# A change to a kernel

A Trainium2 kernel in Tile for eight cores. Each change is traced through the code before it is run; then its result is given, and at the end why.

## The inputs

From the reference program:

~~~python
kernel_name = 'mk_adaln_d1_jaxref_r8_401119'
_drawn_inputs = setup_float32
def setup_float32(seed: int=0):
    np.random.seed(seed)
    _w = jnp.asarray
    def _L0_attn_setup():
        import jax, jax.numpy as jnp
        import numpy as np
        B, SQ, H = (2, 256, 256)
        NH = 16
        HN = H // NH
        key = jax.random.key(0)
        ks = jax.random.split(key, 6)
        query = jax.random.normal(ks[0], (B, SQ, H), dtype=jnp.float32)
        k_in = jax.random.normal(ks[1], (B, SQ, H), dtype=jnp.float32)
        v_in = jax.random.normal(ks[2], (B, SQ, H), dtype=jnp.float32)
        Wqkv = jax.random.normal(ks[3], (3 * H, H), dtype=jnp.float32) * (1.0 / np.sqrt(H))
        Wproj = jax.random.normal(ks[4], (H, H), dtype=jnp.float32) * (1.0 / np.sqrt(H))
        bproj = jnp.zeros((H,), dtype=jnp.float32)
        return {'query': query, 'key': k_in, 'value': v_in, 'Wqkv': Wqkv, 'Wproj': Wproj, 'bproj': bproj}
    _L0_attn_in = _L0_attn_setup()
    def _L0_ffn_setup():
        import jax, jax.numpy as jnp
        import numpy as np
        TOP_K = 2
        key = jax.random.key(0)
        ks = jax.random.split(key, 4)
        G, S, F, E, H = (4, 256, 256, 8, 256)
        return {'x': jax.random.normal(ks[0], (G, S, F), dtype=jnp.float32), 'router_logits': jax.random.normal(ks[1], (F, E), dtype=jnp.float32) * 0.02, 'gating_einsum': jax.random.normal(ks[2], (E, 2, H, F), dtype=jnp.float32) * 0.02, 'linear': jax.random.normal(ks[3], (E, H, F), dtype=jnp.float32) * 0.02, 'per_expert_scale': jnp.ones((E,), dtype=jnp.float32), 'router_scale': jnp.ones((F,), dtype=jnp.float32)}
    _L0_ffn_in = _L0_ffn_setup()
    _L0_c = _w((lambda *s: np.random.randn(*s).astype(np.float32) * 0.05)(4, 256))
    _L0_wmod = _w((lambda *s: np.random.randn(*s).astype(np.float32) * 0.05)(256, 6 * 256) * 256 ** (-0.5))
    _d = {'L0_attn_query': _L0_attn_in['query'], 'L0_attn_key': _L0_attn_in['key'], 'L0_attn_value': _L0_attn_in['value'], 'L0_attn_Wqkv': _L0_attn_in['Wqkv'], 'L0_attn_Wproj': _L0_attn_in['Wproj'], 'L0_attn_bproj': _L0_attn_in['bproj'], 'L0_ffn_router_logits': _L0_ffn_in['router_logits'], 'L0_ffn_gating_einsum': _L0_ffn_in['gating_einsum'], 'L0_ffn_linear': _L0_ffn_in['linear'], 'L0_ffn_per_expert_scale': _L0_ffn_in['per_expert_scale'], 'L0_ffn_router_scale': _L0_ffn_in['router_scale'], 'L0_c': _L0_c, 'L0_wmod': _L0_wmod}
    _x0 = _d['L0_attn_query']
    _d['L0_attn_query'] = jax.random.normal(jax.random.fold_in(jax.random.key(0), 1), (4, 512, 256), dtype=_x0.dtype)
    del _x0
    return _d
def setup_float32(seed=0):
    import zlib
    import numpy as np
    out = dict(_drawn_inputs(seed))
    spreads = {'L0_attn_bproj': (0.0, 0.326),
     'L0_ffn_per_expert_scale': (1.0, 0.6),
     'L0_ffn_router_scale': (1.0, 0.6)}
    factors = {'L0_ffn_router_logits': 8.0, 'L0_ffn_gating_einsum': 8.0, 'L0_ffn_linear': 8.0}
    for name, (base, spread) in spreads.items():
        noise = np.random.default_rng([zlib.crc32(name.encode()), seed]).standard_normal(out[name].shape)
        drawn = base * np.exp(spread * noise) if base else spread * noise
        out[name] = jnp.asarray(drawn.astype(out[name].dtype))
    for name, factor in factors.items():
        out[name] = (out[name] * factor).astype(out[name].dtype)
    return out
def setup_inputs():
    return {k: jnp.asarray(v).astype(jnp.bfloat16) for k, v in setup_float32(0).items()}
~~~

## The kernel

This version passes the check below. Lines that stand in the diff are not repeated here, as marked.

~~~python
import concourse.bass as bass
import concourse.tile as tile
from concourse import mybir
from concourse.masks import make_identity
from concourse.replica_groups import get_cc_xor_peer_info
BF = mybir.dt.bfloat16
F32 = mybir.dt.float32
U32 = mybir.dt.uint32
# ... lines 9 to 14 stand in the diff
    base = arm.logical - arm.logical % 8
    total = 0
    for r in range(1, 8):
        p = get_cc_xor_peer_info(base + r, r, node_id_4=arm.node_id_4)
        total += bin(p.peer_dma_mask).count("1")
    return total
def kernel(tc, ins, outs):
    nc = tc.nc
    with (
        tc.sbuf_pool(name="sb", bufs=1) as sb,
        tc.sbuf_pool(name="wk", bufs=2) as wk,
        tc.psum_pool(name="psS", bufs=2) as psS,
        tc.psum_pool(name="psT", bufs=2) as psT,
        tc.psum_pool(name="psC", bufs=2) as psC,
        tc.manual_schedule(),
    ):
        _body(tc, nc, ins, outs, sb, wk, psS, psT, psC)
# ... lines 32 to 41 stand in the diff
    c4 = T("c4", [4, 256], BF)
    S.dma_start(out=c4[:], in_=ins["L0_c"][:, :])
    load_x(0)
    wm = T("wm", [128, 2, 1536], BF)
    wmod = ins["L0_wmod"].rearrange("(c p) n -> p c n", p=128)
    xT = T("xT", [128, 4, 2, 512], BF)
    def load_xT(b):
# ... lines 49 to 68 stand in the diff
    load_x(3)
    load_xT(3)
    SY.dma_start(out=wm[:, :, 512:1536], in_=wmod[:, :, 512:1536])
    xo = T("xo", [128, 2, 256], BF)
    SY.dma_start(
        out=xo[:],
        in_=x[bass.ds(bq, 1), bass.ds(half * 256, 256), :].rearrange("o (t p) f -> p (o t) f", p=128),
    )
    wp = T("wp", [128, 2, 256], BF)
    SY.dma_start(out=wp[:], in_=ins["L0_attn_Wproj"].rearrange("(c p) n -> p c n", p=128))
    wg = T("wg", [128, 8, 2, 512], BF)
    wl = T("wl", [128, 8, 2, 256], BF)
    ge = ins["L0_ffn_gating_einsum"].rearrange("e g h f -> e (g h) f")
    for e in range(8):
        SY.dma_start_transpose(out=wg[:, e, :, :], in_=ge[e])
    for j in range(2):
        SY.dma_start(out=wl[:, 4 * j : 4 * j + 4], in_=ins["L0_ffn_linear"][4 * j : 4 * j + 4].rearrange("e (c p) f -> p e c f", p=128))
    ident = T("ident", [128, 128], BF)
    make_identity(nc, ident[:])
    wT = T("wT", [128, 2, 384], BF)
    V.memset(wT[:], 0.0)
    cen = T("cen", [128, 2, 256], BF)
    V.memset(cen[:], -1.0 / 256)
    for c in range(2):
        V.tensor_tensor(cen[:, c, 128 * c : 128 * c + 128], ident[:], cen[:, c, 128 * c : 128 * c + 128], ALU.add)
    Vs = T("Vs", [128, 4, 4, 4, 17], BF)
    V.memset(Vs[:], 1.0)
    ones = T("ones", [128, 128], BF)
    V.memset(ones[:], 1.0)
    eps5 = T("eps5", [128, 1])
    V.memset(eps5[:], 1e-5)
    onesf = T("onesf", [128, 128])
    G.memset(onesf[:], 1.0)
    econst = T("econst", [128, 1])
    G.memset(econst[:], E_)
    mhalf = T("mhalf", [128, 4])
    G.memset(mhalf[:], -0.5)
    iota8 = T("iota8", [128, 8])
    G.iota(iota8[:], [[1, 8]], channel_multiplier=0, allow_small_or_imprecise_dtypes=True)
    bp = T("bp", [128, 2, 1], BF)
    bpb = T("bpb", [128, 256], BF)
    rl = T("rl", [128, 2, 8], BF)
    rs = T("rs", [128, 2, 1], BF)
    pes = T("pes", [128, 8], BF)
    with nc.allow_non_contiguous_dma(reason="tiny vectors"):
        G.dma_start(out=rs[:], in_=ins["L0_ffn_router_scale"].rearrange("(c p o) -> p c o", p=128, o=1))
        G.dma_start(out=rl[:], in_=ins["L0_ffn_router_logits"].rearrange("(c p) e -> p c e", p=128))
# ... lines 116 to 126 stand in the diff
    def stats(b, ts=range(4)):
        for t in ts:
            V.bn_stats(st[b][:, t, :], xs[:, b, t, :])
    def rst(b, act):
        for t in range(4):
            V.bn_aggr(mv[b][:, t, :], st[b][:, t, :])
        if act:
            S.activation(rstd[b][:, :, 0], mv[b][:, :, 1], AF.Ln, bias=eps5[:])
            S.activation(rsb[b][:], rstd[b][:, :, 0], AF.Exp, scale=-0.5)
            S.activation(rstd[b][:, :, 0], rstd[b][:, :, 0], AF.Exp, scale=-0.5)
        else:
            V.tensor_scalar(rstd[b][:, :, 0], mv[b][:, :, 1], 1e-5, None, ALU.add)
# ... lines 139 to 153 stand in the diff
        if eng is S:
            S.copy(Wb[:, b], pwb[:, :, 0:320])
# ... lines 156 to 179 stand in the diff
    pcf = pc[:].rearrange("p c k -> p (c k)")
    S.activation(ec[:], pcf, AF.Exp, scale=-1.0)
    V.tensor_scalar(ec[:], ec[:], 1e30, 1.0, ALU.min, ALU.add)
    V.reciprocal(ec[:], ec[:])
    sc = T("sc", [128, 8])
    V.tensor_tensor(sc[:], ec[:], pcf, ALU.mult)
    schl = T("schl", [128, 2, 2, 4], BF)
    scv = sc[:].rearrange("p (c k) -> p c k", c=2)
    V.tensor_copy(schl[:, :, 0, :], scv)
# ... lines 189 to 195 stand in the diff
    sa = T("modA", [128, 4, 4])
    V.tensor_copy(sa[:], pm[:, :, 4:8])
    V.tensor_tensor(sa[:], sa[:], pm[:, :, 0:4], ALU.add)
    ca1 = T("ca1", [128, 2, 4])
# ... lines 200 to 206 stand in the diff
    for j, k in enumerate((1, 0)):
        S.copy(wT[:, :, 128 * j : 128 * j + 128].rearrange("p c (i d) -> p c i d", i=4)[:, :, :, 0:16], pw[:, k].rearrange("p c (i d) -> p c i d", i=4))
    S.copy(wT[:, :, 256:384].rearrange("p c (j v) -> p c j v", j=2), pw[:, 2].unsqueeze(2).to_broadcast([128, 2, 2, 64]))
# ... lines 210 to 216 stand in the diff
        P.matmul(pqb[:, 4:8], wT[:, c, 256:384], sab[:, c, :], start=(c == 0), stop=(c == 1))
    qb = T("qb", [128, 4])
    vb = T("vb", [128, 2, 1])
    S.copy(qb[:], pqb[:, 0:4])
    for j in range(2):
        S.copy(vb[64 * j : 64 * j + 64, :, 0], pqb[64 * j : 64 * j + 64, 4:8].rearrange("p (c j) -> p c j", j=2)[:, :, j])
    qkv_q(0)
    wmodb(1, S)
    stats(1)
    rst(1, False)
    units = [(0, 0), (0, 1), (1, 0), (1, 1), (2, 0), (3, 0), (2, 1), (3, 1)]
    PTs = {}
    pctx = {}
# ... lines 230 to 237 stand in the diff
                P.matmul(
                    ps[:, h, 128 * kc : 128 * kc + 128],
                    KT[32 * i : 32 * i + 16, b, 128 * kc : 128 * kc + 128],
                    QT[32 * i : 32 * i + 16, b, 128 * qt : 128 * qt + 128],
                    start=True, stop=True,
                )
        S.activation(PTs[k][:, 2 * hp : 2 * hp + 2].rearrange("p h k q -> p h (k q)"), ps[:], AF.Exp, scale=0.25)
# ... lines 245 to 261 stand in the diff
        V.tensor_scalar(tmp, g, 0.0, 0.5, ALU.is_ge, ALU.subtract)
        V.tensor_scalar(o, g, -1.0, None, ALU.mult)
        V.tensor_tensor(o, o, g, ALU.max)
        V.scalar_tensor_tensor(o, o, 0.25, tmp, ALU.max, ALU.mult)
    modB = T("modB", [128, 8, 1])
    ga = T("ga", [128, 2, 1])
    gtmp = T("gtmp", [128, 2, 1])
    cb1 = T("cb1", [128, 2, 1])
    sbm = modB
    gab = T("gab", [128, 256])
    gbb = T("gbb", [128, 256])
    gt1 = T("gt1", [128, 256])
# ... lines 274 to 280 stand in the diff
        V.tensor_copy(modB[:], pm2[:, :, 1:2])
        V.tensor_tensor(modB[:], modB[:], pm2[:, :, 0:1], ALU.add)
        clampsign(ga[:], modB[:, 0:2, :], gtmp[:])
        G.tensor_scalar(cb1[:], modB[:, 4:6, :], 1.0, None, ALU.add)
# ... lines 285 to 291 stand in the diff
                P.matmul(pgb[:], schl[:, c, hl, bass.ds(pbq, 1)].to_broadcast([128, 128]), wm[:, c, col : col + 256], start=(n == 0), stop=(n == 3))
                n += 1
        clampsign(o, pgb[:], gt1[:])
# ... lines 295 to 301 stand in the diff
        V.tensor_tensor(WpT[:, :, 0:256], pwp[:], gab[:].unsqueeze(1).to_broadcast([128, 2, 256]), ALU.mult)
        G.tensor_tensor(bgab[:], bpb[:], gab[:], ALU.mult)
        for t in range(2):
            G.tensor_tensor(xob[:, t], bgab[:], xo[:, t], ALU.add)
    rsl = T("rsl", [128, 2, 1])
    RA = T("RA", [128, 2, 16])
    R0 = T("R0", [128, 2, 8])
    R1 = T("R1", [128, 2, 8])
    R1h = T("R1h", [128, 2, 2, 8], BF)
    R2 = T("R2", [128, 2, 8])
    R2h = T("R2h", [128, 2, 2, 8], BF)
    RB = T("RB", [128, 2, 8])
    prs = T("prs", [128, 16])
    xoT = T("xoT", [128, 2, 256], BF)
    xr = T("xr", [128, 2, 8])
    pesf = T("pesf", [128, 8])
    def prepC():
        G.tensor_scalar(rsl[:], rs[:], 1.0 / 16, None, ALU.mult)
        for c in range(2):
            G.tensor_scalar(R0[:, c], rl[:, c], rsl[:, c], None, ALU.mult)
# ... lines 322 to 328 stand in the diff
        V.scalar_tensor_tensor(R1[:], prs[:, 0:8].unsqueeze(1).to_broadcast([128, 2, 8]), -1.0 / 256, RA[:, :, 0:8], ALU.mult, ALU.add)
        G.tensor_copy(R1h[:, :, 0, :], R1[:])
        G.tensor_tensor(R1h[:, :, 1, :], R1[:], R1h[:, :, 0, :], ALU.subtract)
        for c in range(2):
            G.tensor_scalar(R2[:, c], R1[:, c], ga[:, c], None, ALU.mult)
# ... lines 334 to 346 stand in the diff
                for hl in range(2):
                    P.matmul(prw[:, c, :], wp[:, fc, 128 * c : 128 * c + 128], R2h[:, fc, hl, :], start=(n == 0), stop=(n == 3))
                    n += 1
        for t in range(2):
            for c in range(2):
                P.matmul(prw[:, 2 + t, :], onesf[:], RB[:, c], start=(c == 0), stop=False)
            n = 0
            for c in range(2):
                for hl in range(2):
                    P.matmul(prw[:, 2 + t, :], xoT[:, c, 128 * t : 128 * t + 128], R1h[:, c, hl, :], start=False, stop=(n == 3))
                    n += 1
        V.tensor_copy(WpT[:, :, 256:264], prw[:, 0:2])
        V.tensor_tensor(WpT[:, :, 264:272], prw[:, 0:2], WpT[:, :, 256:264], ALU.subtract)
        V.tensor_copy(xr[:], prw[:, 2:4])
    x2 = T("x2", [128, 2, 256])
    h2T = T("h2T", [128, 2, 2, 128], BF)
# ... lines 363 to 371 stand in the diff
        st2, mv2, ve, r2 = W1("st2", n=6), W1("mv2", n=2), W1("ve"), W1("r2")
        V.bn_stats(st2[:], x2[:, qt])
        V.bn_aggr(mv2[:], st2[:])
        V.tensor_scalar(ve[:], mv2[:, 1:2], 1e-5, None, ALU.add)
        G.tensor_tensor(r2[:], ve[:], mhalf[:, 0:1], ALU.pow)
        lg = W1("lg", n=8)
        V.tensor_tensor(lg[:], py[:, 256:264], xr[:, qt], ALU.add)
# ... lines 379 to 385 stand in the diff
            S.activation(h2T[:, qt, 0, :], pt[:, 0, :], AF.Identity, bias=sbm[:, 2], scale=cb1[:, 0])
        else:
            V.tensor_scalar(h2T[:, qt, 0, :], pt[:, 0, :], cb1[:, 0], sbm[:, 2], ALU.mult, ALU.add)
        V.tensor_scalar(h2T[:, qt, 1, :], pt[:, 1, :], cb1[:, 1], sbm[:, 3], ALU.mult, ALU.add)
        ch[qt] = (lg, r2)
    def chain_b(qt):
        lg, r2 = ch[qt]
        V.scalar_tensor_tensor(lg[:], lg[:], r2[:], prs[:, 8:16], ALU.mult, ALU.add)
        m8, i8, i8f = W1("m8", n=8), W1("i8", U32, 8), W1("i8f", n=2)
        hsq = W1("hsq", BF, 256)
# ... lines 396 to 402 stand in the diff
        ms, rr, dl, ee, w1, w2 = W1("ms"), W1("rr"), W1("dl"), W1("ee"), W1("w1"), W1("w2")
        V.tensor_scalar(ms[:], pss[:, 0:1], 1.0 / 256, 1e-6, ALU.mult, ALU.add)
        G.tensor_tensor(rr[:], ms[:], mhalf[:, 0:1], ALU.pow)
        A, B = W1("A", n=8), W1("B", n=8)
        V.scalar_tensor_tensor(A[:], iota8[:], i8f[:, 0:1], pesf[:], ALU.is_equal, ALU.mult)
        V.scalar_tensor_tensor(B[:], iota8[:], i8f[:, 1:2], pesf[:], ALU.is_equal, ALU.mult)
        ch[qt] = (m8, rr, dl, ee, w1, w2, A, B)
    def chain_c(qt):
        m8, rr, dl, ee, w1, w2, A, B = ch[qt]
        V.tensor_scalar(dl[:], m8[:, 1:2], m8[:, 0:1], rr[:], ALU.subtract, ALU.mult)
        G.tensor_tensor(ee[:], econst[:], dl[:], ALU.pow)
    def chain_d(qt):
        m8, rr, dl, ee, w1, w2, A, B = ch[qt]
        V.tensor_scalar(w1[:], ee[:], 1.0, None, ALU.add)
        V.reciprocal(w1[:], w1[:])
        V.tensor_tensor(w2[:], w1[:], ee[:], ALU.mult)
        V.tensor_scalar(A[:], A[:], w1[:], None, ALU.mult)
# ... lines 420 to 448 stand in the diff
            for c in range(2):
                k = ep * 4 + e1 * 2 + c
                P.matmul(pas[qt][:], a2[:, e1, c, :], wl[:, 2 * ep + e1, c, :], start=(k == 0), stop=(k == 15))
    def fin(qt):
        yo = W1("yo", n=256)
        V.scalar_tensor_tensor(yo[:], pas[qt][:], 2.0, gbb[:], ALU.mult, ALU.mult)
# ... lines 455 to 460 stand in the diff
            for arm in tc.SwitchCoreId([mybir.EngineType.Pool], n=128):
# ... lines 462 to 473 stand in the diff
    score(0, 0)
    score(0, 1)
    bc(1)
    score(1, 0)
    qkv_k(1)
    qkv_q(1)
    score(1, 1)
    pv(0)
    wmodb(2, V)
    stats(2)
    rst(2, False)
    score(2, 0)
    pv(1)
    bc(2)
    score(2, 1)
    qkv_k(2)
    qkv_q(2)
    wmodb(3, V)
    stats(3)
    rst(3, False)
    score(3, 0)
    prepA()
    pv(2)
    score(3, 1)
    bc(3)
    score(4, 0)
    pv(3)
    qkv_k(3)
    qkv_q(3)
    score(4, 1)
    gate_bc(gab[:], 512)
    G.tensor_scalar(gab[:], gab[:], 2.0, None, ALU.mult)
    prepB()
    score(5, 0)
    pv(4)
    prepC()
    score(5, 1)
    ctxfin(0, 0)
    prepD()
    score(6, 0)
    pv(5)
    ctxfin(0, 1)
    score(6, 1)
    chain_a(0, False)
    gate_bc(gbb[:], 1280)
    score(7, 0)
    pv(6)
    ctxfin(1, 0)
    for q in range(2):
# ... lines 523 to 529 stand in the diff
    chain_c(0)
    gate(0, 1)
    chain_a(1, True)
    chain_d(0)
    lin(0, 0)
    gate(0, 2)
    lin(0, 1)
    chain_b(1)
    gate(0, 3)
    chain_c(1)
    lin(0, 2)
    lin(0, 3)
    gate(1, 0)
    fin(0)
    chain_d(1)
    send(0)
    gate(1, 1)
    lin(1, 0)
    gate(1, 2)
    lin(1, 1)
    gate(1, 3)
    lin(1, 2)
# ... lines 552 to 554 stand in the diff
~~~

## The check

Each version is built for the chip and then run in the instruction-level simulator with its race detector on. The run must end, and the outputs must be finite and agree with the reference within bounds. A version can fail by a data race, a semaphore race, a deadlock, NaN or inf, wrong values, a read of memory that it has not written, or a refusal by the build. The simulator fills memory that was never written with NaN and refuses most reads of bytes that still belong to an earlier tile. Tile gives a tile its slot at its first write; tiles of one tag take their slots in the order in which the code first writes them, while other ready work may be reordered; a deadlock over slots is found when the kernel is built. The race detector takes semaphore waits and drains, with what follows from them, as order. Queue order serves between TensorE's matmuls and transposes, except in the row-tile case below; on another engine it does not order a compute instruction's write after an earlier compute instruction's read, whatever the distance. It also counts as data races, when nothing orders them, two engines on one PSUM bank and 32-partition quadrant, reads included; two matmuls from different row tiles of one tiling mode into one bank and quadrant; and two Pool instructions in which different Q7 cores both read or both write the same 16 partitions, the cores being counted from each operand's start partition. A wait on an engine's compute instruction covers its earlier compute instructions. Most reads of SBUF or PSUM bytes last written under another tensor's name are refused, padding included.

## Change 1, to the kernel above

~~~diff
--- before.py
+++ after.py
@@ -9,6 +9,206 @@
 ALU = mybir.AluOpType
 AF = mybir.ActivationFunctionType
 E_ = 2.718281828459045
+class _Op:
+    __slots__ = ("eng", "fn", "dur", "lat", "reads", "writes", "dma", "preds", "succs", "level", "idx", "start", "end")
+class _Plan:
+    def __init__(self):
+        self.ops, self.tags, self.of_tile = [], {}, {}
+        self.last_pe = None
+    def tile(self, pool, shape, dt, name, tag=None, bufs=2, own=False):
+        lst = self.tags.setdefault((id(pool), tag or name), [[], 0])
+        if len(lst[0]) < bufs:
+            nm = f"{tag or name}_{len(lst[0])}"
+            if tag in ("T", "C"):
+                t = pool.tile([128, 512], F32, name=nm, tag=nm, bufs=1)
+            else:
+                t = pool.tile(shape, dt, name=nm, tag=nm, bufs=1)
+            lst[0].append(t)
+        t = lst[0][lst[1] % bufs]
+        lst[1] += 1
+        if tag not in ("T", "C"):
+            return t
+        n = 1
+        for d in shape[1:]:
+            n *= d
+        v = t[:, 0:n] if dt == F32 else t[:, 0 : (n + 1) // 2].bitcast(dt)
+        v = v[:, 0:n]
+        if len(shape) == 3:
+            v = v.rearrange("p (a b) -> p a b", a=shape[1])
+        elif len(shape) == 4:
+            v = v.rearrange("p (a b c) -> p a b c", a=shape[1], b=shape[2])
+        return v
+    @staticmethod
+    def region(a):
+        dims = list(a.ap)
+        pstride, pn = dims[0]
+        if not isinstance(a.offset, int):
+            return (a.name, 0, 128, 0, 1 << 30)
+        p0 = a.offset // pstride if pstride else 0
+        f0 = a.offset - p0 * pstride
+        span = sum(s * (n - 1) for s, n in dims[1:]) + 1
+        esz = 4 if a.dtype in (F32, U32) else 2
+        return (a.name, p0, p0 + pn, f0 * esz, (f0 + span) * esz)
+    @staticmethod
+    def hit(x, y):
+        return x[0] == y[0] and x[1] < y[2] and y[1] < x[2] and x[3] < y[4] and y[3] < x[4]
+    def add(self, eng, fn, dur, lat, reads, writes, dma=None):
+        o = _Op()
+        o.eng, o.fn, o.dur, o.lat, o.dma = eng, fn, dur, lat, dma
+        o.reads, o.writes = reads, writes
+        o.preds, o.succs, o.idx = {}, [], len(self.ops)
+        self.ops.append(o)
+        return o
+    def engine(self, nc_eng, name):
+        plan = self
+        class E:
+            def __getattr__(self, m):
+                def call(*a, **k):
+                    plan.record(nc_eng, name, m, a, k)
+                return call
+        return E()
+    def record(self, nc_eng, eng, m, a, k):
+        aps = [v for v in list(a) + list(k.values()) if hasattr(v, "ap") and hasattr(v, "offset")]
+        out = k["out"] if "out" in k else a[0]
+        ins_ = [v for v in aps if v is not out]
+        onchip = [v for v in ins_ if str(v.space).find("DRAM") < 0]
+        writes = [self.region(out)] if str(out.space).find("DRAM") < 0 else []
+        reads = [self.region(v) for v in onchip]
+        if m == "matmul" and not k.get("start", True):
+            reads += writes
+        n = 1
+        for d in out.shape[1:]:
+            n *= d
+        psum = any("PS" in str(v.space).upper() for v in aps)
+        f32 = any(v.dtype in (F32, U32) for v in aps if v.shape[1:] and v.shape[-1] > 1)
+        nptr = sum(1 for v in ins_ if v.free_size() == 1)
+        dma = None
+        if "dma" in m:
+            size = n * out.shape[0] * 2
+            dma = max(size / 345e3, 0.02) if "transpose" not in m else size / 292e3
+            dur, lat = 0.45, 0.9
+            if eng == "Pool":
+                dur = 0.6
+        elif eng == "PE":
+            cols = n
+            kk = ins_[0].shape[0]
+            dur = max(cols / 2.0e3, 0.03)
+            if kk <= 32 and m == "matmul":
+                dur *= 0.5
+            if ins_[0].dtype == F32:
+                dur *= 4
+            lat = 0.26
+        elif eng == "ACT":
+            dur, lat = (61 + n if psum else 112 + n) / 1.2e3 + 0.09 * nptr, 0.28
+            if m == "preload_act_table_set":
+                dur = 1.283
+        elif eng == "DVE":
+            if m == "reciprocal":
+                cyc = 62 + 6.2 * n
+            elif psum or f32 or "scalar_tensor" in m or m.startswith("bn"):
+                cyc = 64 + n
+            elif m in ("tensor_scalar", "tensor_copy", "memset"):
+                cyc = 66 + n / 4
+            else:
+                cyc = 66 + n / 2
+            if m == "bn_stats":
+                cyc = 66 + ins_[0].free_size()
+            dur, lat = cyc / 960 + 0.04 * nptr, 0.2
+        else:
+            if k.get("op", a[-1] if a else None) == ALU.pow:
+                dur = 0.37 + 0.137 * n
+            elif m == "memset":
+                dur = n / 1180
+            elif m == "tensor_scalar":
+                dur = 0.1 + n * 0.0028 + 0.09 * nptr
+            else:
+                dur = 0.12 + n * 0.0021
+            lat = 0.2
+        fn = lambda: getattr(nc_eng, m)(*a, **k)
+        if m == "matmul":
+            if not k.get("start", True) and self.last_pe is not None and self.last_pe.writes == writes:
+                q, f0 = self.last_pe, self.last_pe.fn
+                q.fn = lambda: (f0(), fn())
+                q.dur += dur
+                q.reads += reads
+                return
+        o = self.add(eng, fn, dur, lat, reads, writes, dma)
+        if eng == "PE":
+            self.last_pe = o
+    def build(self):
+        last_w, touched = {}, {}
+        for o in self.ops:
+            names = {r[0] for r in o.reads + o.writes}
+            for nme in names:
+                info = self.of_tile.get(nme)
+                if info and nme not in touched:
+                    lst, j, bufs = info
+                    if j >= bufs:
+                        for q in touched.get(lst[j - bufs], []):
+                            o.preds[q.idx] = min(o.preds.get(q.idx, 9), q.lat)
+            for kind, regs in (("r", o.reads), ("w", o.writes)):
+                for r in regs:
+                    for q in touched.get(r[0], []):
+                        if q is o:
+                            continue
+                        raw = any(self.hit(r, w) for w in q.writes)
+                        war = kind == "w" and any(self.hit(r, w) for w in q.reads)
+                        if raw or war:
+                            o.preds[q.idx] = max(o.preds.get(q.idx, 0), q.lat if raw else 0.08)
+            for nme in names:
+                touched.setdefault(nme, []).append(o)
+        for o in self.ops:
+            for i, l in list(o.preds.items()):
+                q = self.ops[i]
+                if q.eng == o.eng and q.dma is None:
+                    o.preds[i] = 0.0 if o.eng == "PE" else min(l, 0.09)
+                q.succs.append(o)
+        for o in reversed(self.ops):
+            o.level = o.dur + (o.dma or 0) + max((o_s.level + o_s.preds[o.idx] for o_s in o.succs), default=0.0)
+    def issue(self, strict=()):
+        self.build()
+        free, dma_free = {}, 0.0
+        todo = list(self.ops)
+        npred = {o.idx: len(o.preds) for o in todo}
+        ready = [o for o in todo if not npred[o.idx]]
+        est = {o.idx: 0.0 for o in ready}
+        ptr = {e: [o for o in todo if o.eng == e] for e in strict}
+        order = []
+        while ready:
+            best = None
+            engs = {}
+            for o in ready:
+                if o.eng in ptr and ptr[o.eng][0] is not o:
+                    continue
+                engs.setdefault(o.eng, []).append(o)
+            for e, lst in engs.items():
+                f = free.get(e, 0.0)
+                t = max(f, min(est[o.idx] for o in lst))
+                cand = max((o for o in lst if est[o.idx] <= t + 0.03), key=lambda o: (o.level, -o.idx))
+                s = max(f, est[cand.idx])
+                if best is None or s < best[0]:
+                    best = (s, cand)
+            s, o = best
+            ready.remove(o)
+            if o.eng in ptr:
+                ptr[o.eng].pop(0)
+            o.start = s
+            free[o.eng] = s + o.dur
+            o.end = s + o.dur
+            if o.dma is not None:
+                b = max(o.end + 0.65, dma_free)
+                dma_free = b + o.dma
+                o.end = dma_free
+            order.append(o)
+            for q in o.succs:
+                est[q.idx] = max(est.get(q.idx, 0.0), o.end + q.preds[o.idx])
+                npred[q.idx] -= 1
+                if not npred[q.idx]:
+                    ready.append(q)
+        assert len(order) == len(self.ops)
+        for o in order:
+            o.fn()
+        return order
 def input_shard_spec():
     return {}
 def _peer_total(arm):
@@ -32,10 +232,15 @@
 def _body(tc, nc, ins, outs, sb, wk, psS, psT, psC):
     out = outs[0]
     x = ins["L0_attn_query"]
-    V, S, P, G, SY = nc.vector, nc.scalar, nc.tensor, nc.gpsimd, nc.sync
+    plan = _Plan()
+    V, S, P, G, SY = (plan.engine(e, n) for e, n in ((nc.vector, "DVE"), (nc.scalar, "ACT"), (nc.tensor, "PE"), (nc.gpsimd, "Pool"), (nc.sync, "SP")))
+    nc.scalar.preload_act_table_set("natural_log_exp_and_others")
+    apid = nc.scalar.partition_id()
+    pid = nc.sync.partition_id()
+    ppid = nc.tensor.partition_id()
+    vpid = nc.vector.partition_id()
     def T(name, shape, dt=F32):
         return sb.tile(shape, dt, name=name)
-    S.preload_act_table_set("natural_log_exp_and_others")
     xs = T("xs", [128, 4, 4, 256], BF)
     def load_x(b):
         SY.dma_start(out=xs[:, b], in_=x[b].rearrange("(t p) f -> p t f", p=128))
@@ -49,20 +254,16 @@
         SY.dma_start_transpose(out=xT[:, b], in_=x[b])
     wq = T("wq", [64, 3, 256], BF)
     wqv = ins["L0_attn_Wqkv"].rearrange("(i b c d) f -> b i d c f", i=4, b=4, c=3, d=16)
-    apid = S.partition_id()
     for i in range(4):
         S.dma_start(out=wq[16 * i : 16 * i + 16], in_=wqv[bass.ds(apid // 2, 1), i].rearrange("o d c f -> (o d) c f"))
     SY.dma_start(out=wm[:, :, 0:512], in_=wmod[:, :, 0:512])
     load_xT(0)
     load_x(1)
     load_xT(1)
-    pid = SY.partition_id()
     bq = pid // 2
     half = pid % 2
-    ppid = P.partition_id()
     poff = (ppid % 2) * 256
     pbq = ppid // 2
-    vpid = V.partition_id()
     voff = (vpid % 2) * 256
     load_x(2)
     load_xT(2)
@@ -116,11 +317,11 @@
         G.dma_start(out=bp[:], in_=ins["L0_attn_bproj"].rearrange("(c p o) -> p c o", p=128, o=1))
         G.dma_start(out=bpb[:], in_=ins["L0_attn_bproj"][:].partition_broadcast(128))
         G.dma_start(out=pes[:], in_=ins["L0_ffn_per_expert_scale"][:].partition_broadcast(128))
-    st = [wk.tile([128, 4, 6], F32, name="st", bufs=4) for _ in range(4)]
-    mv = [wk.tile([128, 4, 2], F32, name="mv", bufs=4) for _ in range(4)]
-    rstd = [wk.tile([128, 4, 1], F32, name="rstd", bufs=4) for _ in range(4)]
-    rsb = [wk.tile([128, 4], BF, name="rsb", bufs=4) for _ in range(4)]
-    rbc = [wk.tile([128, 512], BF, name="rbc", bufs=4) for _ in range(4)]
+    st = [plan.tile(wk, [128, 4, 6], F32, "st", bufs=4, own=True) for _ in range(4)]
+    mv = [plan.tile(wk, [128, 4, 2], F32, "mv", bufs=4, own=True) for _ in range(4)]
+    rstd = [plan.tile(wk, [128, 4, 1], F32, "rstd", bufs=4, own=True) for _ in range(4)]
+    rsb = [plan.tile(wk, [128, 4], BF, "rsb", bufs=4, own=True) for _ in range(4)]
+    rbc = [plan.tile(wk, [128, 512], BF, "rbc", bufs=4, own=True) for _ in range(4)]
     Wb = T("Wb", [128, 4, 2, 320], BF)
     KT = T("KT", [128, 4, 512], BF)
     QT = T("QT", [128, 4, 256], BF)
@@ -139,15 +340,15 @@
             G.tensor_tensor(rstd[b][:, :, 0], rstd[b][:, :, 0], mhalf[:], ALU.pow)
             G.tensor_copy(rsb[b][:], rstd[b][:, :, 0])
     def bc(b):
-        pb = psT.tile([128, 512], BF, name="prb", tag="T")
+        pb = plan.tile(psT, [128, 512], BF, "prb", "T")
         for t in range(4):
             P.transpose(pb[:, 128 * t : 128 * t + 128], rsb[b][:, t : t + 1].to_broadcast([128, 128]), ident[:])
         V.tensor_copy(rbc[b][:], pb[:])
     def wmodb(b, eng):
-        cab = wk.tile([128, 2, 256], BF, name="cab")
+        cab = plan.tile(wk, [128, 2, 256], BF, "cab")
         for c in range(2):
             V.tensor_scalar(cab[:, c], cen[:, c], ca1[:, c, b : b + 1], None, ALU.mult)
-        pwb = psS.tile([128, 2, 512], F32, name="pwb", tag="S")
+        pwb = plan.tile(psS, [128, 2, 512], F32, "pwb", "S")
         for m in range(2):
             for c in range(2):
                 P.matmul(pwb[:, m, 0:320], cab[:, c, 128 * m : 128 * m + 128], wT[:, c, 0:320], start=(c == 0), stop=(c == 1))
@@ -156,24 +357,24 @@
         else:
             V.tensor_copy(Wb[:, b], pwb[:, :, 0:320])
     def qkv_k(b):
-        pk = psT.tile([128, 512], F32, name="pk", tag="T")
+        pk = plan.tile(psT, [128, 512], F32, "pk", "T")
         for c in range(2):
             P.matmul(pk[:], Wb[:, b, c, 0:128], xT[:, b, c, :], start=(c == 0), stop=(c == 1))
         V.tensor_tensor(KT[:, b, :], pk[:], rbc[b][:], ALU.mult)
     def qkv_q(b):
-        pq = psT.tile([128, 512], F32, name="pq", tag="T")
+        pq = plan.tile(psT, [128, 512], F32, "pq", "T")
         for c in range(2):
             P.matmul(pq[:, 0:256], Wb[:, b, c, 128:256], xT[:, b, c, bass.ds(poff, 256)], start=(c == 0), stop=(c == 1))
         for t in range(4):
             for c in range(2):
                 P.matmul(pq[:, 256 + 64 * t : 320 + 64 * t], xT[:, b, c, 128 * t : 128 * t + 128], Wb[:, b, c, 256:320], start=(c == 0), stop=(c == 1))
-        q0 = wk.tile([128, 256], BF, name="q0")
+        q0 = plan.tile(wk, [128, 256], BF, "q0")
         V.tensor_tensor(q0[:], pq[:, 0:256], rbc[b][:, bass.ds(voff, 256)], ALU.mult)
         V.tensor_scalar(QT[:, b, :], q0[:], qb[:, b : b + 1], None, ALU.add)
         V.tensor_tensor(Vs[:, b, :, :, 0:16].rearrange("p t i d -> p t i d"), pq[:, 256:512].rearrange("p (t i d) -> p t i d", t=4, i=4),
                         rstd[b][:].unsqueeze(3).to_broadcast([128, 4, 4, 16]), ALU.mult)
     stats(0, [0, 1])
-    pc = psT.tile([128, 2, 4], BF, name="pc", tag="T")
+    pc = plan.tile(psT, [128, 2, 4], BF, "pc", "T")
     for c in range(2):
         P.transpose(pc[:, c, :], c4[:, 128 * c : 128 * c + 128], ident[0:4, 0:4])
     ec = T("ec", [128, 8])
@@ -189,7 +390,7 @@
     V.tensor_tensor(schl[:, :, 1, :], scv, schl[:, :, 0, :], ALU.subtract)
     stats(0, [2, 3])
     rst(0, True)
-    pm = psT.tile([128, 4, 8], F32, name="pm", tag="T")
+    pm = plan.tile(psT, [128, 4, 8], F32, "pm", "T")
     for j in range(4):
         for c in range(2):
             P.matmul(pm[:, j, :], wm[:, c, 128 * j : 128 * j + 128], schl[:, c].rearrange("p h k -> p (h k)"), start=(c == 0), stop=(c == 1))
@@ -200,7 +401,7 @@
     V.tensor_scalar(ca1[:], sa[:, 2:4, :], 1.0, None, ALU.add)
     sab = T("sab", [128, 2, 4], BF)
     G.tensor_copy(sab[:], sa[:, 0:2, :])
-    pw = psC.tile([128, 3, 2, 64], BF, name="pw", tag="C")
+    pw = plan.tile(psC, [128, 3, 2, 64], BF, "pw", "C")
     for k in range(3):
         for c in range(2):
             P.transpose(pw[:, k, c, :], wq[:, k, 128 * c : 128 * c + 128], ident[0:64, 0:64])
@@ -210,7 +411,7 @@
     wmodb(0, S)
     bc(0)
     qkv_k(0)
-    pqb = psC.tile([128, 8], F32, name="pqb", tag="C")
+    pqb = plan.tile(psC, [128, 8], F32, "pqb", "C")
     for c in range(2):
         P.matmul(pqb[:, 0:4], wT[:, c, 128:256], sab[:, c, :], start=(c == 0), stop=(c == 1))
     for c in range(2):
@@ -230,8 +431,8 @@
     def score(k, hp):
         b, qt = units[k]
         if hp == 0:
-            PTs[k] = wk.tile([128, 4, 4, 128], BF, name="PT", bufs=3)
-        ps = psS.tile([128, 2, 512], F32, name="ps", tag="S")
+            PTs[k] = plan.tile(wk, [128, 4, 4, 128], BF, "PT", bufs=3, own=True)
+        ps = plan.tile(psS, [128, 2, 512], F32, "ps", "S")
         for kc in range(4):
             for h in range(2):
                 i = 2 * hp + h
@@ -245,17 +446,17 @@
     def pv(k):
         b, qt = units[k]
         if qt not in pctx:
-            pctx[qt] = psC.tile([128, 16, 17], F32, name="pctx", tag="C")
+            pctx[qt] = plan.tile(psC, [128, 16, 17], F32, "pctx", "C")
         for i in range(4):
             for kc in range(4):
                 P.matmul(pctx[qt][:, 4 * b + i, :], PTs[k][:, i, kc, :], Vs[:, b, kc, i, :], start=(kc == 0), stop=(kc == 3), skip_group_check=True)
     ctxT = T("ctxT", [128, 2, 2, 128], BF)
     def ctxfin(qt, c):
-        rc = wk.tile([128, 8, 1], F32, name="rc")
-        cx = wk.tile([128, 8, 16], BF, name="cx")
+        rc = plan.tile(wk, [128, 8, 1], F32, "rc")
+        cx = plan.tile(wk, [128, 8, 16], BF, "cx")
         V.reciprocal(rc[:], pctx[qt][:, 8 * c : 8 * c + 8, 16:17])
         V.tensor_tensor(cx[:], pctx[qt][:, 8 * c : 8 * c + 8, 0:16], rc[:].to_broadcast([128, 8, 16]), ALU.mult)
-        pct = psT.tile([128, 128], BF, name="pct", tag="T")
+        pct = plan.tile(psT, [128, 128], BF, "pct", "T")
         P.transpose(pct[:], cx[:].rearrange("p n d -> p (n d)"), ident[:])
         V.tensor_scalar(ctxT[:, qt, c, :], pct[:], vb[:, c], None, ALU.add)
     def clampsign(o, g, tmp):
@@ -274,7 +475,7 @@
     bga = T("bga", [128, 2, 1])
     xob = T("xob", [128, 2, 256])
     def prepA():
-        pm2 = psT.tile([128, 8, 2], F32, name="pm2", tag="T")
+        pm2 = plan.tile(psT, [128, 8, 2], F32, "pm2", "T")
         for j in range(8):
             for c in range(2):
                 P.matmul(pm2[:, j, :], wm[:, c, 512 + 128 * j : 640 + 128 * j], schl[:, c, :, bass.ds(pbq, 1)].rearrange("p h k -> p (h k)"), start=(c == 0), stop=(c == 1))
@@ -285,7 +486,7 @@
         G.tensor_scalar(ga[:], ga[:], 2.0, None, ALU.mult)
         G.tensor_tensor(bga[:], bp[:], ga[:], ALU.mult)
     def gate_bc(o, col):
-        pgb = psT.tile([128, 256], F32, name="pgb", tag="T")
+        pgb = plan.tile(psT, [128, 256], F32, "pgb", "T")
         n = 0
         for c in range(2):
             for hl in range(2):
@@ -295,7 +496,7 @@
     WpT = T("WpT", [128, 2, 272], BF)
     bgab = T("bgab", [128, 256])
     def prepB():
-        pwp = psT.tile([128, 2, 256], BF, name="pwp", tag="T")
+        pwp = plan.tile(psT, [128, 2, 256], BF, "pwp", "T")
         for c in range(2):
             for fc in range(2):
                 P.transpose(pwp[:, c, 128 * fc : 128 * fc + 128], wp[:, fc, 128 * c : 128 * c + 128], ident[:])
@@ -322,7 +523,7 @@
             G.tensor_scalar(RA[:, c, 0:8], R0[:, c], cb1[:, c], None, ALU.mult)
             G.tensor_scalar(RA[:, c, 8:16], R0[:, c], sbm[:, 2 + c], None, ALU.mult)
         G.tensor_copy(pesf[:], pes[:])
-        pr = psT.tile([128, 16], F32, name="pr", tag="T")
+        pr = plan.tile(psT, [128, 16], F32, "pr", "T")
         for c in range(2):
             P.matmul(pr[:], onesf[:], RA[:, c], start=(c == 0), stop=(c == 1))
         V.tensor_copy(prs[:], pr[:])
@@ -334,13 +535,13 @@
             G.tensor_scalar(RB[:, c], R1[:, c], bga[:, c], None, ALU.mult)
         G.tensor_copy(R2h[:, :, 0, :], R2[:])
         G.tensor_tensor(R2h[:, :, 1, :], R2[:], R2h[:, :, 0, :], ALU.subtract)
-        pxo = psT.tile([128, 2, 256], BF, name="pxo", tag="T")
+        pxo = plan.tile(psT, [128, 2, 256], BF, "pxo", "T")
         for t in range(2):
             for c in range(2):
                 P.transpose(pxo[:, c, 128 * t : 128 * t + 128], xo[:, t, 128 * c : 128 * c + 128], ident[:])
         V.tensor_copy(xoT[:], pxo[:])
     def prepD():
-        prw = psT.tile([128, 4, 8], F32, name="prw", tag="T")
+        prw = plan.tile(psT, [128, 4, 8], F32, "prw", "T")
         for c in range(2):
             n = 0
             for fc in range(2):
@@ -363,9 +564,9 @@
     wbc = T("wbc", [128, 2, 8, 128], BF)
     ch = {}
     def W1(name, dt=F32, n=1):
-        return wk.tile([128, n], dt, name=name)
+        return plan.tile(wk, [128, n], dt, name)
     def chain_a(qt, act):
-        py = psT.tile([128, 272], F32, name="py", tag="T")
+        py = plan.tile(psT, [128, 272], F32, "py", "T")
         for c in range(2):
             P.matmul(py[:], ctxT[:, qt, c, :], WpT[:, c, :], start=(c == 0), stop=(c == 1))
         V.tensor_tensor(x2[:, qt], py[:, 0:256], xob[:, qt], ALU.add)
@@ -379,7 +580,7 @@
         V.tensor_tensor(lg[:], lg[:], py[:, 264:272], ALU.add)
         xn2 = W1("xn2", BF, 256)
         V.tensor_scalar(xn2[:], x2[:, qt], mv2[:, 0:1], r2[:], ALU.subtract, ALU.mult)
-        pt = psT.tile([128, 2, 128], BF, name="pt2", tag="T")
+        pt = plan.tile(psT, [128, 2, 128], BF, "pt2", "T")
         for c in range(2):
             P.transpose(pt[:, c, :], xn2[:, 128 * c : 128 * c + 128], ident[:])
         if act:
@@ -396,7 +597,7 @@
         V.tensor_tensor(hsq[:], h2T[:, qt].rearrange("p c q -> p (c q)"), h2T[:, qt].rearrange("p c q -> p (c q)"), ALU.mult)
         V.max(m8[:], lg[:])
         V.max_index(i8[:], m8[:], lg[:])
-        pss = psT.tile([128, 2], F32, name="pss", tag="T")
+        pss = plan.tile(psT, [128, 2], F32, "pss", "T")
         for c in range(2):
             P.matmul(pss[:], hsq[:, 128 * c : 128 * c + 128], ones[:, 0:2], start=(c == 0), stop=(c == 1))
         V.tensor_copy(i8f[:], i8[:, 0:2])
@@ -420,29 +621,30 @@
         wt = W1("wt", BF, 8)
         V.scalar_tensor_tensor(wt[:], B[:], w2[:], A[:], ALU.mult, ALU.add)
         for g in range(2):
-            pb = psT.tile([128, 4, 128], F32, name="pb", tag="T")
+            pb = plan.tile(psT, [128, 4, 128], F32, "pb", "T")
             for e in range(4):
                 P.matmul(pb[:, e, :], wt[:, 4 * g + e : 4 * g + e + 1].to_broadcast([128, 128]), ident[:], start=True, stop=True)
             S.copy(wbc[:, qt, 4 * g : 4 * g + 4, :], pb[:])
     mine = [T(f"mine{q}", [128, 256], BF) for q in range(2)]
     pas, gls, a1s, a2s, pgs = {}, {}, {}, {}, {}
     def gate(qt, ep):
-        pg = psS.tile([128, 2, 512], F32, name="pg", tag="S")
+        pg = plan.tile(psS, [128, 2, 512], F32, "pg", "S")
         for e1 in range(2):
             e = 2 * ep + e1
             for m in range(4):
                 for c in range(2):
                     P.matmul(pg[:, e1, 128 * m : 128 * m + 128], wg[:, e, c, 128 * m : 128 * m + 128], h2T[:, qt, c, :], start=(c == 0), stop=(c == 1))
-        gl = wk.tile([128, 2, 256], BF, name="gl", bufs=4)
+        gl = plan.tile(wk, [128, 2, 256], BF, "gl", bufs=4, own=True)
         S.activation(gl[:], pg[:, :, 0:256], AF.Gelu_apprx_tanh)
-        a1 = wk.tile([128, 2, 2, 128], BF, name="a1", bufs=4)
+        plan.ops[-1].reads.append(("table", 0, 1, 0, 1))
+        a1 = plan.tile(wk, [128, 2, 2, 128], BF, "a1", bufs=4, own=True)
         V.tensor_tensor(a1[:].rearrange("p e c q -> p e (c q)"), gl[:], pg[:, :, 256:512], ALU.mult)
         a1s[qt, ep] = a1
     def lin(qt, ep):
         if ep == 0:
-            pas[qt] = psC.tile([128, 256], F32, name="pa", tag="C")
+            pas[qt] = plan.tile(psC, [128, 256], F32, "pa", "C")
         a1 = a1s[qt, ep]
-        a2 = wk.tile([128, 2, 2, 128], BF, name="a2", bufs=4)
+        a2 = plan.tile(wk, [128, 2, 2, 128], BF, "a2", bufs=4, own=True)
         for e1 in range(2):
             V.tensor_tensor(a2[:, e1], a1[:, e1], wbc[:, qt, 2 * ep + e1 : 2 * ep + e1 + 1, :].to_broadcast([128, 2, 128]), ALU.mult)
         for e1 in range(2):
@@ -455,6 +657,8 @@
         V.tensor_tensor(mine[qt][:], yo[:], x2[:, qt], ALU.add)
     every = [T(f"every{q}", [128, 8, 256], BF) for q in range(2)]
     def send(qt):
+        plan.add("Pool", lambda: send_now(qt), 1.5, 5.0, [plan.region(mine[qt][:]), plan.region(every[qt][:])], [])
+    def send_now(qt):
         ev = every[qt]
         with tc.collective(replica_groups=[list(range(8))], shared_outs=[ev[:]], sems=1, stream=f"s{qt}") as cc:
             (recv,) = cc.sems
@@ -462,12 +666,12 @@
                 rank = arm.logical % 8
                 if rank == 0:
                     cc.wait_entry_barrier(synchronizes=[ev[:]])
-                    G.tensor_copy(ev[:, 0, :], mine[qt][:])
+                    nc.gpsimd.tensor_copy(ev[:, 0, :], mine[qt][:])
                     cc.wait_inc(recv, _peer_total(arm), acquire=[ev[:]])
                 else:
                     p = get_cc_xor_peer_info(arm.logical, rank, node_id_4=arm.node_id_4)
                     cc.remote_dma(ev[:, rank, :], mine[qt][:], remote_sem=recv, pid=p.peer_pid, routing_id=p.peer_routing_id, dma_engine_mask=p.peer_dma_mask)
-        SY.dma_start(
+        nc.sync.dma_start(
             out=out.rearrange("b (s t p) f -> t p (b s) f", p=128, t=2)[qt],
             in_=ev[:],
         )
@@ -523,7 +727,8 @@
         G.memset(every[q][:], 0.0)
     score(7, 1)
     chain_b(0)
-    S.preload_act_table_set("gelu_apprx_tanh_and_others")
+    exps = [plan.region(t[:]) for t in PTs.values()]
+    plan.add("ACT", lambda: nc.scalar.preload_act_table_set("gelu_apprx_tanh_and_others"), 1.283, 0.0, exps, [("table", 0, 1, 0, 1)])
     gate(0, 0)
     pv(7)
     ctxfin(1, 1)
@@ -552,3 +757,4 @@
     lin(1, 3)
     fin(1)
     send(1)
+    plan.issue(strict=("SP",))
~~~

### Trace

1. The hunks, in the diff's order.
- `_Op` and `_Plan` are new: a recorder that computes regions, builds predecessors and issues a list schedule. `plan.tile` replaces pool rotation with named bufs=1 tiles (`a2_0`..`a2_3`, `T_0`, `T_1`, `C_0`, and so on).
- `_body`: `V, S, P, G, SY` become recorders. The table preload and the four `partition_id()` reads go straight to `nc`.
- The inner `partition_id()` lines are removed, since they now stand at the top.
- `st`, `mv`, `rstd`, `rsb`, `rbc` become `plan.tile` with 4 slots.
- `prb`, `pk`, `pq`, `pc`, `pm`, `pw`, `pqb`, `pctx`, `pct`, `pm2`, `pgb`, `pwp`, `pr`, `pxo`, `prw`, `py`, `pt2`, `pss`, `pb`, `pa` become views of `[128, 512]` F32 tiles under tags T and C. `pwb`, `ps`, `pg` go under S.
- `cab`, `q0`, `rc`, `cx`, `PT`, `W1`, `gl`, `a1`, `a2` move to `plan.tile`.
- `gate` adds a pseudo-read `("table", 0, 1, 0, 1)`. The Gelu preload becomes an op that writes it.
- `send` becomes one Pool op, whose body uses `nc.gpsimd` and `nc.sync`.
- `plan.issue(strict=("SP",))` ends the body and emits everything.

2. Does a recorded instruction keep its operands? `record` collects APs from positional and keyword arguments, so `bias=`, `scale=` and pointer scalars are included. `out` is `k["out"]` or `a[0]`. The lambda closes over that call's own `a` and `k`. A register offset gives the region `(a.name, 0, 128, 0, 1 << 30)`, which is conservative. Nothing is lost here.

3. Does the view helper size its views correctly? `pq` is [128, 512] F32, so `t[:, 0:512]`. `prb` is [128, 512] BF: `t[:, 0:256].bitcast(BF)`, then `[:, 0:512]`, 1024 bytes. `pctx` has 16*17 = 272 columns and `pw` has 3*2*64 = 384 BF in 192 words. Each fits one 2 KiB bank. PSUM holds two S tiles of two banks, two T and two C: 4 + 2 + 2 = 8 banks, the whole partition.

4. Is slot reuse ordered? In `build`, ops on the same tile name get a predecessor where regions hit as read after write, write after read or write after write. `of_tile` is empty, so the tag branch does nothing. Two successive users of `T_0` whose regions do not overlap may therefore be interleaved, for example `pss` (bytes 0 to 8) after something that used only higher bytes. That still leaves the bytes right, and Tile adds the bank waits on what is issued.

5. Are the constants written before use? `make_identity(nc, ident[:])` is emitted at once, ahead of all recorded ops. `V.memset(wT[:], 0.0)` and the like are recorded first, and later readers hit them. `every[q]` is memset through `G`, and `send` lists `every` and `mine` as reads, so it follows both.

6. The table pseudo-region: `gate` appends a read on `plan.ops[-1]`, which is the activation just recorded. The preload op writes that region and lists `exps`, the regions of the PT tiles, as reads; since Exp activations write PT, it follows them. The two early Exp activations on `rstd` and `ec` feed data that reaches the PT tiles. Order holds.

7. The matmul merge is next. The lines are `if not k.get("start", True) and self.last_pe is not None and self.last_pe.writes == writes:`, then `q.fn = lambda: (f0(), fn())`, `q.reads += reads`, `return`. An accumulating matmul is folded into the last recorded PE op, however many DVE ops were recorded between them. Question: is there a pair where an operand's writer was recorded between?
- `wmodb`: both `cab` halves are written before the first matmul, and the two adjacent matmuls per `m` merge harmlessly.
- `chain_a`, `chain_b`, `qkv_k`, `prepD`: the operands are produced before the group's first matmul.
- `lin` spreads one group over four calls: `start=(k == 0)`, `k = ep * 4 + e1 * 2 + c`.

8. Running `lin` for qt = 0. `lin(0, 0)`: k = 0 starts an op, and k = 1..3 merge into it. Then `gate(0, 2)` records PE ops, so `lin(0, 1)` with k = 4 sees other writes and becomes a new op. `chain_b(1)` and `gate(0, 3)` follow, so `lin(0, 2)` with k = 8 is a new op, call it M, and k = 9..11 merge into M. The next printed line is `lin(0, 3)`, with no PE call between. It records two DVE ops, `V.tensor_tensor(a2[:, e1], ...)`, and then k = 12 with start False. `last_pe` is M, and its `writes` is the same region of `pas[0][:]`. So k = 12..15 merge into M, whose idx is lower than both DVE ops.

9. What does `build` make of that? It walks `self.ops` in idx order. At M, `touched` for the `a2` tile of `lin(0, 3)` decides the edge. The tag `a2` has bufs=4, and calls (0,0), (0,1), (0,2), (0,3) take `a2_0`, `a2_1`, `a2_2`, `a2_3`. `a2_3` is therefore new and `touched` has nothing, so M gets no predecessor for it. When the two DVE writes come up, `war` is true against M's reads, so M becomes their predecessor. The edge is reversed.

10. Can the issue order rescue it? `issue` emits a successor only after its predecessor: the DVE writes become ready after M is taken. `for o in order: o.fn()` emits k = 8..15 first. Matmuls k = 12..15 then take `a2_3` as stationary operand before any instruction has written that tile. The only other user of `a2_3` is `lin(1, 3)`, recorded later and ordered behind. Tile orders what it is given, so it sees a read with no earlier write.

11. The second case is `lin(1, 2)` then `lin(1, 3)`; the lines between are partly printed, and the last hunk shows `lin(1, 3)` directly at its start. There `a2_3` would hold qt 0's data: stale values, met later than step 10.

12. The `with nc.allow_non_contiguous_dma` block now only records its DMAs, and they are emitted after it closes. The Trainium skill does not say whether the builder refuses them, so this stays a lesser possibility.

13. Ranking: the fault of steps 8 to 10 holds on every schedule the planner can produce, because the edge is in the graph itself. It reads a tile that has no slot or holds fill bytes, so a read of never-written memory is forecast, ahead of any stale value in qt 1. A refusal over the non-contiguous loads would come sooner, but no printed line establishes it.

Verdict before the run: it reads memory that it has not written, or goes out of bounds (chance of passing: 4 in 100).

### Result

The version read memory that it had not written, or went out of bounds.

~~~text
concourse.bass_interp.WorkerFailure: Worker process crashed during simulation: 1 (exit code 1), 2 (exit code 1), 3 (exit code 1), 4 (exit code 1), 5 (exit code 1), 6 (exit code 1), 7 (exit code 1), 8 (exit code 1)
Worker 1 raised RuntimeError: Attempt to read data for sbuf tensor a2_3_275 (id: 151) accessed memory that's uninitialized
(The other workers' errors are in this exception's `raised`, and on stderr.)
~~~

## Trying a fix

Steps 7 to 10 found it: `a2_3_275` in the message is `a2_3`, read by the matmuls of `lin(0, 3)` folded into the op of `lin(0, 2)`. A repair can refuse the fold when an op recorded since writes an operand; the merge test does that for `lin(1, 3)` too.

~~~diff
--- before.py
+++ after.py
@@ -127,5 +127,5 @@
         fn = lambda: getattr(nc_eng, m)(*a, **k)
         if m == "matmul":
-            if not k.get("start", True) and self.last_pe is not None and self.last_pe.writes == writes:
+            if not k.get("start", True) and self.last_pe is not None and self.last_pe.writes == writes and not any(self.hit(r, w) for p in self.ops[self.last_pe.idx + 1 :] for w in p.writes for r in reads):
                 q, f0 = self.last_pe, self.last_pe.fn
                 q.fn = lambda: (f0(), fn())
~~~

The matmul with k = 12 now becomes its own op, recorded behind both DVE writes of `a2_3`, so `build` gives it read-after-write edges to them and to the earlier accumulation. Later k fold into it. Groups whose operands precede them still fold. No tile or bank is added. The remaining risk is a fault that the crash hid, in the collective's ordering or in shared PSUM banks; none shows in the printed lines, so a pass is likelier. Chance of passing: 80 in 100.

The patched version passed the check.

The run confirms that testing operand writers before a fold ends the read of unwritten `a2_3`; the patched version was not run on a chip. The patch cures the fault and keeps the planner, giving up only the folds of `lin(0, 3)` into `lin(0, 2)` and `lin(1, 3)` into `lin(1, 2)`. The run does not test `lin(1, 3)` alone. The new test looks at writes, so an op that read a partial sum between two matmuls would still be passed over; no printed group has one.

## Why change 1 failed

The deciding rule comes from the code: a folded op keeps its old place, so a read must not join it across its writer. Before the change each call went straight to its engine in code order, so Tile saw the multiplies ahead of the matmuls that read them. A chip would be harmed: the emitted program multiplies with `a2` values not yet computed, a wrong order fixed by the code. Not run on a chip.

The trace in hindsight. The forecast was right. Steps 8 to 10 decided it, and the message names the tile that step 9 derived. Step 7 holds for the groups that it names, and `lin` is the one that spreads a group over several calls. Step 6 gives a false reason: `rst(0, True)` alone has two Exp activations, and the one that writes `rstd[0]` feeds `Vs`, not the PT tiles. Its order before the Gelu preload still holds, because `pv(0)` reads `Vs` and the first PT tile, and `score(3, 0)` rewrites that tile after `pv(0)`.

Step 2 goes too far with "Nothing is lost here": in `clampsign`, `V.tensor_tensor(o, o, g, ALU.max)` passes one object as output and input, so `v is not out` drops that read from `reads`. No edge is missing, since the write covers the same region.

Step 11 is false where it says that lines between `lin(1, 2)` and `lin(1, 3)` are partly printed: there are none, since `lin(1, 2)` stands right before the mark for lines 552 to 554 and the last hunk begins at line 552 with `lin(1, 3)`. Its second case is therefore real, and the patched version's merge test blocks that fold as well. The pass also settles step 12's doubt: the build accepts the recorded non-contiguous loads.

To carry over. When a recorder or scheduler folds an accumulating matmul into an earlier op, check that no op recorded between them writes the folded matmul's operands, or reads or writes its partial sum, since dependence edges follow the earlier op's place.
